# A change to a kernel

A Trainium2 kernel in raw Bass. Each change is traced through the code before it is run; then its result is given, and at the end why.

## The inputs

From the reference program:

~~~python
kernel_name = 'mk_gnn_resnorm_d4_gnn_r32_0ad430'
~~~

The reference program's inputs, by name, type and shape:

~~~text
x: float32 [3125, 128]
src: int32 [53125]
dst: int32 [53125]
edge_attr_20: float32 [53125, 20]
edge_attr_64: float32 [53125, 64]
edge_weight: float32 [53125]
L0_gnn_eps: float32 [4]
L0_gnn_W1: float32 [4, 32, 128]
L0_gnn_b1: float32 [4, 32]
L0_gnn_g1: float32 [4, 32]
L0_gnn_bt1: float32 [4, 32]
L0_gnn_W2: float32 [4, 32, 32]
L0_gnn_b2: float32 [4, 32]
L0_gnn_g2: float32 [4, 32]
L0_gnn_bt2: float32 [4, 32]
L0_gnn_W3: float32 [4, 128, 32]
L0_gnn_b3: float32 [4, 128]
L1_gnn_W1: float32 [128, 320]
L1_gnn_b1: float32 [128]
L1_gnn_W2: float32 [128, 128]
L1_gnn_b2: float32 [128]
L1_gnn_U1: float32 [128, 256]
L1_gnn_c1: float32 [128]
L1_gnn_U2: float32 [128, 128]
L1_gnn_c2: float32 [128]
L2_gnn_W1: float32 [3, 128, 256]
L2_gnn_W2: float32 [3, 256, 128]
L2_gnn_gamma: float32 [3, 256]
L2_gnn_beta: float32 [3, 256]
L2_gnn_t: float32 [3]
L3_gnn_W_in: float32 [128, 128]
L3_gnn_b_in: float32 [128]
L3_gnn_W_f: float32 [128, 20]
L3_gnn_b_f: float32 [128]
L3_gnn_W_out: float32 [128, 128]
L3_gnn_b_out: float32 [128]
~~~

## The kernel

This version passes the check below. Parts that the changes do not touch are left out, as marked.

~~~python
import numpy as np
import concourse.bass as bass
import concourse.mybir as mybir
from contextlib import ExitStack
F32, BF16, F16 = mybir.dt.float32, mybir.dt.bfloat16, mybir.dt.float16
I32, I16 = mybir.dt.int32, mybir.dt.int16
ALU = mybir.AluOpType
ACT = mybir.ActivationFunctionType
AX = mybir.AxisListType
N = 3125
E = 53125
D = 128
P = 125
NT = N // P
NC = E // P
CR = 85
CJ = NC // CR
WN = 20
NW = (N + WN - 1) // WN
F = 4
WG = 4
NG = (NW + WG - 1) // WG
WCOLS = NT * WN
WBASE = 512
NKEY = NW
SC = 4
KEPT = 9500
PW = 450
PIECES = [(j, j * PW, min(PW, N - j * PW)) for j in range((N + PW - 1) // PW)]
NP = len(PIECES)
ACT_P = [0, 2, 4]
DVE_P = [1, 3, 5, 6]
GL, GH = 4, 32
FE, FR = 64, 20
ROW = 24
ONE_C, RCUT_C, DST_C, SRC_C = 20, 21, 22, 23
AL, AH = 3, 256
EPS_MSG = 1e-7
EPS_BN = 1e-5
EPS_LN = 1e-5
BAND = 4.0
REACH = 11.0
LARGE = 32768.0
# ... lines 44 to 50 stand in the diff
EW, PAIR = 128, 2
PAIRS = -(-E // (PAIR * EW))
TP = PAIRS // 2
MW = 64
MT = -(-N // MW)
VISITS = PAIRS + MT - 1
KB, RING, LAG = 3, 4, 2
EDGE_VISITS, SLOTS, DEPTH = PAIRS + NT - 1, 8, 4
assert PAIRS == 2 * TP and VISITS == 256 and EDGE_VISITS % 8 == 0 and N - (MT - 1) * MW < MW
RW = 6
class Steps:
    def __init__(self, eng, sem, base=0, apart=False):
        self.eng, self.sem, self.base, self.n, self.apart = eng, sem, base, 0, apart
    def __call__(self, ins):
        self.n += 1
        ins.then_inc(self.sem, 1)
        self.eng.wait_ge(self.sem, self.base + self.n)
        if self.apart:
            self.eng.nop(nofuse=True)
class Words:
    def __init__(self, region, at=0, end=None):
        self.region, self.at, self.end = region, at, end or region.shape[1]
    def __call__(self, rows, cols, dt=F32):
        words = cols if dt in (F32, I32) else (cols + 1) // 2
        ap = self.region[:, self.at:self.at + words]
        self.at += words
        assert self.at <= self.end, (self.at, self.end)
        return (ap if dt == F32 else ap.bitcast(dt))[0:rows, 0:cols]
def build(nc, a, out):
    ctx = ExitStack()
    with ctx, nc.allow_non_contiguous_dma(reason="small columns"):
        used, held = {}, []
        def sem(name):
            used[name] = used.get(name, 0) + 1
            held.append(nc.alloc_semaphore(f"{name}_{used[name]}"))
            return held[-1]
        def phase(body, *args, **options):
            body(G, *args, **options)
            nc.clear_and_free_semaphores(held)
            held.clear()
            nc.all_engine_barrier()
        adj_all = ctx.enter_context(nc.sbuf_tensor("adj", [128, NT * N + WN - 5], F16))
        adj = adj_all[0:P, 0:NT * N].rearrange("p (s n) -> p s n", n=N)
        work = ctx.enter_context(nc.sbuf_tensor("work", [128, 4 * N], F32))
        extra = ctx.enter_context(nc.sbuf_tensor("extra", [128, 2048], F32))
        small = ctx.enter_context(nc.sbuf_tensor("small", [128, 1256], F32))
        ranges = ctx.enter_context(nc.sbuf_tensor("ranges", [1, RW], I32))
        ident = ctx.enter_context(nc.sbuf_tensor("ident", [128, 128], F32))
        pay = ctx.enter_context(nc.sbuf_tensor("pay", [P, 2 * SC * ROW], F32))
        ps = ctx.enter_context(nc.psum_tensor("ps", [128, 8, 512], F32))
        T = [work[:, k * N:(k + 1) * N] for k in range(4)]
        p_rows = nc.dram_tensor("p_rows", (N, D), F32, kind="Internal").ap()
        h_rows = nc.dram_tensor("h_rows", (N, D), F32, kind="Internal").ap()
        edge_rows = nc.dram_tensor("edge_rows", (PAIR * PAIRS * EW, ROW), F32, kind="Internal").ap()
        deg_row = nc.dram_tensor("deg_row", (1, N), F32, kind="Internal").ap()
        places = nc.dram_tensor("places", (P, NC), I32, kind="Internal").ap()
        over_d = nc.dram_tensor("over_d", (NC,), I32, kind="Internal").ap()
        x_kept = nc.dram_tensor("x_kept", (D, N), F32, kind="Internal").ap()
        G = dict(nc=nc, a=a, out=out, sem=sem, adj=adj, adj_all=adj_all[0:P, :], over_d=over_d, adj_words=adj_all[:, :].bitcast(F32), work=work, small=small, extra=extra,
                 ranges=ranges, ident=ident, ps=ps, T=T, p_rows=p_rows, h_rows=h_rows, edge_rows=edge_rows,
                 deg_row=deg_row, x_kept=x_kept, pay=pay, places=places)
        index = Words(work, KEPT)
        keep = dict(key_v=index(P, F * NW), low_v=index(P, F * NW), key_c=index(P, NC + 1), low_c=index(P, NC + 1),
                    over_n=index(1, 1, I32), over=index(1, NC, I32), place_i=index(P, NC, I32))
        phase(prepare, keep)
        phase(adjacency, keep)
        phase(gin)
        first = mlp_first(G)
        phase(layernorm, save_degree=True, early=first)
        phase(edge_mlp, first)
        phase(layernorm)
        phase(genconv)
        rows = interaction_store(G)
        phase(interaction, rows)
        phase(layernorm)
        phase(store)
def first_of_all(q):
    return isinstance(q, int) and q == 0
MAGIC = 12582912.0
def prepare(G, keep):
# ... lines 131 to 144 left out
    keys, keym, start, extra = w_(CR, 2 * NKEY), w_(CR, 2 * NKEY), w_(CR, NW), w_(CR, NW)
# ... lines 146 to 155 left out
    before, rest = w_(P, P, BF16), w_(P, P, BF16)
# ... lines 157 to 165 left out
    with nc.Block() as block:
# ... lines 167 to 175 left out
        def _(eng):
# ... lines 177 to 198 left out
            with eng.Fori(0, NB // 2) as i:
# ... lines 200 to 206 left out
        def _(eng):
# ... lines 208 to 212 left out
            with eng.Fori(0, NB // 2) as i:
# ... lines 214 to 217 left out
        def _(eng):
# ... lines 219 to 237 left out
            with eng.Fori(0, NB // 2) as i:
# ... lines 239 to 243 left out
        def _(eng):
# ... lines 245 to 334 left out
            with eng.Fori(1, NB // 2) as i:
# ... lines 336 to 344 left out
def adjacency(G, keep):
# ... lines 346 to 371 left out
    def groups(eng, body):
        with eng.Fori(0, (NG - 2) // 2) as i:
            body(i * 2, 0, WG)
            body(i * 2 + 1, 1, WG)
        body(NG - 2, 0, WG)
        body(NG - 1, 1, NW - (NG - 1) * WG)
    def listed(eng):
        return nc.s_assert_within(eng.value_load(over_n[0:1, 0:1], min_val=1, max_val=NC), 1, NC)
    with nc.Block() as block:
# ... lines 381 to 395 left out
        def _(eng):
# ... lines 397 to 400 left out
            def body(g, parity, n):
                for k in range(n):
                    if k % 2 == 0:
                        both = min(2, n - k)
                        eng.wait_ge(s_used, g * GV + (k + both - 1) * F + F)
                        at = low3[:, bass.ds(g * WG + k, both), :]
                        eng.tensor_tensor(lows4[:, k:k + both, :, :],
                                          iota3.unsqueeze(1).to_broadcast([P, both, P, F]),
                                          at.unsqueeze(2).to_broadcast([P, both, P, F]), ALU.is_equal)
                    for v in range(F):
                        if by_act(k, v):
                            continue
                        at = bass.ds(g * WG + (k + v * NW), 1)
                        eng.tensor_scalar(ring[k][v], code, key_v[:, at], None, ALU.is_equal).then_inc(s_code, 1)
            groups(eng, body)
# ... lines 416 to 418 left out
            with eng.Fori(0, count) as i:
# ... lines 420 to 434 left out
        def _(eng):
# ... lines 436 to 446 left out
            def body(g, parity, n):
                for k in range(n):
                    eng.wait_ge(s_used, g * GV + k * F + F + GV)
                    if k in BY_ACT and (not isinstance(g, int) or (g + 1) * WG + k < NW):
                        near(g + 1, k)
                    w = g * WG + k
                    cols = min(WN, N - w * WN) if isinstance(w, int) else WN
                    out = adj[:, :, w * WN:w * WN + cols] if isinstance(w, int) else adj[:, :, bass.ds(w * WN, cols)]
                    eng.activation(out, ps[0:P, parity * WG + k, 0:WCOLS].rearrange("p (s c) -> p s c", c=WN)[:, :, 0:cols],
                                   ACT.Copy).then_inc(s_kept, 1)
            groups(eng, body)
        @block.tensor
        def _(eng):
            for _ in range(GV):
                eng.nop(nofuse=True).then_inc(s_used, 1)
            def body(g, parity, n):
                for k in range(n):
                    eng.wait_ge(s_kept, g * WG + k + 1)
                    for v in range(F):
                        if by_act(k, v):
                            eng.wait_ge(s_near, g * GA + (BY_ACT.index(k) + 1))
                            eng.wait_ge(s_code, g * GD + hots_before(k, v))
                        else:
                            eng.wait_ge(s_code, g * GD + (hots_before(k, v) + 1))
                        eng.matmul(ps[0:P, parity * WG + k, 0:WCOLS], lows[k][:, v, :], ring[k][v],
                                   start=v == 0, stop=v == F - 1).then_inc(s_used, 1)
            groups(eng, body)
            eng.wait_ge(s_x, 1)
            count = listed(eng)
            with eng.Fori(0, count) as i:
                eng.wait_ge(s_x, i + 1)
                eng.matmul(ps[0:P, 0, 0:WCOLS], low_x, code_x, start=True, stop=True).then_inc(s_sum, 1)
def gin(G):
# ... lines 480 to 519 left out
    X, S = T[1], T[2]
# ... lines 521 to 541 left out
    with nc.Block() as block:
        @block.sync
        def _(eng):
# ... lines 545 to 560 left out
            with eng.Fori(1, GIN_TURNS) as q:
# ... lines 562 to 566 left out
        def _(eng):
# ... lines 568 to 571 left out
            with eng.Fori(0, GIN_TURNS) as q:
# ... lines 573 to 684 left out
        def _(eng):
# ... lines 686 to 701 left out
            for l in range(GL):
# ... lines 703 to 731 left out
                with eng.Fori(1, FULL) as i:
# ... lines 733 to 866 left out
    R = work[:, R_AT:4 * N]
# ... lines 868 to 907 left out
    deg, update = T[1][0:1, :], T[1]
# ... lines 909 to 912 left out
    READ = VISITS - 4
    def visits_of(eng, v, n):
        at = visit[0:1, max(v, 0):min(v + n, VISITS)]
# ... lines 916 to 1185 left out
            for j, c0, cw in PIECES:
                eng.matmul(ps[:, j, 0:cw], b2u, deg[:, c0:c0 + cw], start=False, stop=False, skip_group_check=True)
            eng.wait_ge(s_back, 16)
            for j, c0, cw in PIECES:
                eng.matmul(ps[:, j, 0:cw], u1a, x[:, c0:c0 + cw], start=False, stop=True,
                           skip_group_check=True).then_inc(s_u, 1)
            for j, c0, cw in PIECES:
                eng.wait_ge(s_uo, j + 1)
                eng.matmul(ps[:, j, 0:cw], u2, R[:, c0:c0 + cw], start=True, stop=True).then_inc(s_o, 1)
def genconv(G):
    nc, a, sem, small, ranges, ident, ps, adj, T, x_kept = (
        G[k] for k in ("nc", "a", "sem", "small", "ranges", "ident", "ps", "adj", "T", "x_kept"))
    pay, places, edge_rows = G["pay"], G["places"], G["edge_rows"]
    x, den = T[1], T[3]
    h1 = [T[2], T[3]]
    w2 = G["extra"][:, 0:2 * D].rearrange("p (k c) -> p k c", k=2)
    s_, x_, o_ = Words(small), Words(G["extra"]), Words(T[0])
    high_e = o_(P, 24 * D, F16)
    acc = o_(D, N, BF16)
    low_e = x_(P, 24 * D, F16)
    low_e_last, high_e_last = x_(P, D, F16), x_(P, D, F16)
    apart = x_(P, APART * D, F16)
    msg, msg_last = T[2][0:P, 0:(NT - 1) * D], x_(P, D)
    e = [s_(P, D) for _ in range(RINGS)]
    w1 = s_(D, AH)
    vec = s_(D, 4)
    t_all = s_(D, AL)
    logits, ext, lim, top, spread = (s_(D, n) for n in (2, 2, 3, 3, 1))
    minus_t, widest, narrow = s_(D, AL), s_(D, 1), s_(D, 1)
    shift_s = top[:, 0:1]
    before_f, steps_f, later = s_(1, 1), s_(1, 1), s_(D, 1)
    stats, mv, sd, scale, shift, tmp, epsc = (s_(D, n) for n in (12 * NP, 2, 1, 2, 2, 1, 1))
    greatest, eps_m = s_(D, NP), s_(D, 1)
    place = s_(P, 2 * SC, I32)
    spare = s_(PAIR * PAIRS * EW - E, ROW)
    pay3 = pay[:, :].rearrange("p (k f) -> p k f", f=ROW)
    SETS = range(2)
    TURNS = NC // (2 * SC)
    EACH = (TURNS - GIN_TURNS) // AL
    groups = [(g, range(4 * g, min(NT, 4 * g + 4))) for g in range((NT + 3) // 4)]
    NGR = len(groups)
    FROM = NT - APART
    ORDER = [(0, s) for s in range(NT)] + [(1, s) for s in range(FROM, NT)] + [(1, s) for s in range(FROM)]
    TILES = len(ORDER)
    assert TAIL[1] == APART and NGR <= NP and NT == 25 and groups[-1][1] == range(NT - 1, NT)
    X_ACT, X_DVE = [0, 2, 4, 6], [1, 3, 5]
    R_ACT, R_DVE = [0, 2, 4, 6], [1, 3, 5]
    M_ACT, M_DVE = [3, 4, 5, 6], [0, 1, 2]
    s_saved, s_t, s_w1, s_w2 = sem("x_saved"), sem("t_loaded"), sem("w1_loaded"), sem("w2_loaded")
    s_v, s_spread, s_top, s_band = sem("vector_step"), sem("spread_ready"), sem("spread_reduced"), sem("bands_ready")
    s_before, s_eps = sem("band_count_ready"), sem("message_floor_ready")
    s_y, s_e, s_w, s_hi, s_rest, s_lo = (sem(n) for n in ("exponent_ready", "exp_ready", "weighted_ready", "high_ready",
                                                          "rest_ready", "low_ready"))
    s_ma, s_mv = sem("messages_by_scalar"), sem("messages_by_vector")
    s_tr = sem("nodes_transposed")
    s_used, s_sum, s_read = sem("parts_used"), sem("piece_summed"), sem("piece_taken")
    s_shift, s_inv, s_weight, s_num = (sem(n) for n in ("shift_ready", "den_inverted", "weight_ready", "sums_weighted"))
    s_mask, s_more = sem("aggregate_marked"), sem("later_band")
    s_h1, s_h1o, s_var, s_sd, s_aff = (sem(n) for n in ("hidden_product", "hidden_read_out", "variance",
                                                        "deviation", "affine"))
    s_ra, s_rs, s_rv = sem("hidden_by_scalar"), sem("hidden_scaled"), sem("hidden_by_vector")
    s_acc, s_copied, s_max, s_scale = (sem(n) for n in ("aggregate_cleared", "x_copied", "piece_greatest",
                                                       "message_scale_ready"))
    s_spare, s_spared = sem("spare_rows_ready"), sem("spare_rows_written")
    s_pay, s_sc = [sem(f"edges_loaded_{b}") for b in "ab"], [sem(f"edges_scattered_{b}") for b in "ab"]
    s_x, s_xa, s_xv, s_back = (sem(n) for n in ("x_product", "x_by_scalar", "x_by_vector", "x_restored"))
    def first_band(eng, l):
        if l == 0:
            return 0
        eng.wait_ge(s_before, l)
        return eng.value_load(ranges[0:1, l * 2 + 1:l * 2 + 2], min_val=0, max_val=1 << 20)
    def band_count(eng, l):
        eng.wait_ge(s_band, l + 1)
        return eng.value_load(ranges[0:1, l * 2:l * 2 + 1], min_val=1, max_val=1 << 20)
    def x_ready(eng, l, j):
        if j in X_ACT:
            eng.wait_ge(s_xa, l * len(X_ACT) + X_ACT.index(j) + 1)
        else:
            eng.wait_ge(s_xv, l * len(X_DVE) + X_DVE.index(j) + 1)
    def steps(eng, first, end, body):
# ... lines 1266 to 1274 stand in the diff
        return high_e_last if isinstance(s, int) and s == NT - 1 else high_e[:, column(s)]
    def low_of_exp(s):
        return low_e_last if isinstance(s, int) and s == NT - 1 else low_e[:, column(s)]
    def low_of_sum(s):
        return high_of_exp(s)
    def high_of_sum(s):
        return apart[:, column(s - FROM)] if isinstance(s, int) and s >= FROM else low_of_exp(s)
    def part_of(p, s):
        return (high_of_exp, low_of_exp, low_of_sum, high_of_sum)[p](s)
    def of_node(s):
        return msg[:, s * D:(s + 1) * D] if s < NT - 1 else msg_last
    def of_group(g):
        return msg[:, g * 4 * D:(g + 1) * 4 * D] if g < NGR - 1 else msg_last
    with nc.Block() as block:
        @block.sync
        def _(eng):
            eng.dma_start(t_all, a["agg_t"].rearrange("(o l) -> o l", o=1).to_broadcast([D, AL])).then_inc(s_t, 16)
            eng.dma_start(x_kept[:, :], T[0]).then_inc(s_saved, 16)
            eng.wait_ge(s_spare, 2)
            eng.dma_start(edge_rows.rearrange("(p c) f -> p c f", p=EW)[E % EW:EW, PAIR * PAIRS - 1, :],
                          spare).then_inc(s_spared, 16)
            eng.wait_ge(s_spared, 16)
            def fill(q, b, n=SC):
                if not first_of_all(q):
                    eng.wait_ge(s_sc[b], q * (16 * SC))
                c = (q * 2 + b) * SC + GIN_TURNS * 2 * SC
                eng.dma_start(pay3[:, b * SC:b * SC + n, :], a["edge_pay"][bass.ds(c * P, n * P), :]
                              .rearrange("(k p) f -> p k f", p=P)).then_inc(s_pay[b], 16)
                eng.dma_start(place[:, b * SC:b * SC + n], places[:, bass.ds(c, n)]).then_inc(s_pay[b], 16)
            for b in SETS:
                fill(0, b)
            with eng.Fori(1, TURNS - GIN_TURNS) as q:
                for b in SETS:
                    fill(q, b)
            fill(TURNS - GIN_TURNS, 0, NC - TURNS * 2 * SC)
            eng.wait_ge(s_sc[0], 16 * ((TURNS - GIN_TURNS) * SC + NC - TURNS * 2 * SC))
            eng.wait_ge(s_sc[1], 16 * (TURNS - GIN_TURNS) * SC)
            eng.wait_ge(s_back, 16)
        @block.gpsimd
        def _(eng):
            def scatter(q, b, n=SC):
                eng.wait_ge(s_pay[b], q * 32 + 32)
                eng.nop(nofuse=True)
                for k in range(b * SC, b * SC + n):
                    eng.indirect_dma_start(edge_rows[:, :], bass.IndirectOffsetOnAxis(ap=place[:, k:k + 1], axis=0),
                                           pay[:, k * ROW:(k + 1) * ROW], None).then_inc(s_sc[b], 16)
            for l in range(AL):
                eng.wait_ge(s_spread, l + 1)
                eng.partition_all_reduce(top, lim, D, bass.bass_isa.ReduceOp.max).then_inc(s_top, 1)
                if l == 0:
                    eng.wait_ge(s_copied, 1)
                    eng.wait_ge(s_saved, 16)
                    eng.wait_ge(s_max, NP)
                    eng.wait_ge(s_tr, NGR)
                else:
                    eng.wait_ge(s_x, l * NP)
                eng.memset(acc, 0.0).then_inc(s_acc, 1)
                with eng.Fori(0, EACH) as i:
                    for b in SETS:
                        scatter(i + l * EACH, b)
            for q in range(AL * EACH, TURNS - GIN_TURNS):
                for b in SETS:
                    scatter(q, b)
            scatter(TURNS - GIN_TURNS, 0, NC - TURNS * 2 * SC)
        @block.vector
        def _(eng):
            step = Steps(eng, s_v)
            marked, relus = 0, 0
            for j, c0, cw in PIECES:
                eng.tensor_reduce(greatest[:, j:j + 1], T[0][:, c0:c0 + cw], axis=AX.X, op=ALU.max).then_inc(s_max, 1)
            eng.memset(epsc, EPS_BN)
            eng.memset(eps_m, EPS_MSG).then_inc(s_eps, 1)
            eng.memset(before_f, 0.0)
            eng.memset(spare[:, 0:SRC_C], 0.0).then_inc(s_spare, 1)
            eng.memset(spare.bitcast(I32)[:, SRC_C:ROW], N - 1).then_inc(s_spare, 1)
            step(eng.memset(ext[:, 1:2], 0.0))
            eng.wait_ge(s_t, 16)
            step(eng.tensor_scalar(minus_t, t_all, -1.0, None, ALU.mult))
            for l in range(AL):
                t_l = t_all[:, l:l + 1]
# ... lines 1355 to 1384 left out
                with eng.Fori(0, count) as b:
# ... lines 1386 to 1416 left out
                    def produce(n, end):
                        if n + 2 < end:
                            weighted(n + 2)
                        rest(n)
                        if n + 1 < end:
# ... lines 1422 to 1425 left out
                    def add_to_x(p, j, scale):
# ... lines 1427 to 1432 left out
                        eng.scalar_tensor_tensor(x[:, c0:c0 + cw], y, widest[:, 0:1], x[:, c0:c0 + cw],
                                                 ALU.mult, ALU.add).then_inc(s_read, 1)
# ... lines 1435 to 1445 left out
                    for j, c0, cw in PIECES:
                        y, w = sum_of(0, j)
                        eng.scalar_tensor_tensor(w, y, 1e-30, acc[:, c0:c0 + cw], ALU.max, ALU.add).then_inc(s_read, 1)
                    for n in range(NT, TILES):
                        produce(n, TILES)
                    eng.wait_ge(s_read, r * (4 * NP) + 2 * NP)
                    for j, c0, cw in PIECES:
                        y, w = sum_of(1, j)
                        eng.scalar_tensor_tensor(w, y, 1.0 / SPLIT, w, ALU.mult, ALU.add).then_inc(s_read, 1)
                    eng.wait_ge(s_read, r * (4 * NP) + 3 * NP)
# ... lines 1456 to 1492 left out
                affine(0)
                step(statistics(1, PIECES[2:]))
                gathered(1)
                affine(1)
                eng.wait_ge(s_aff, l * 2 + 2)
                for j in R_DVE:
                    h = h1[1][:, PIECES[j][1]:PIECES[j][1] + PIECES[j][2]]
                    eng.tensor_scalar(h, h, scale[:, 1:2], shift[:, 1:2], ALU.mult, ALU.add).then_inc(s_rs, 1)
                for j in R_DVE:
                    h = h1[1][:, PIECES[j][1]:PIECES[j][1] + PIECES[j][2]]
                    relus += 1
                    eng.wait_ge(s_rs, relus)
                    eng.tensor_scalar(h, h, 0.0, None, ALU.max).then_inc(s_rv, 1)
                if l + 1 < AL:
                    step(eng.tensor_copy(steps_f, ranges[0:1, l * 2:l * 2 + 1]))
                    step(eng.tensor_tensor(before_f, before_f, steps_f, ALU.add))
                    eng.tensor_copy(ranges[0:1, l * 2 + 3:l * 2 + 4], before_f).then_inc(s_before, 1)
                for j, c0, cw in PIECES:
                    if j in X_DVE:
                        eng.wait_ge(s_x, l * NP + j + 1)
                        eng.tensor_scalar(x[:, c0:c0 + cw], ps[:, j, 0:cw], 0.0, None, ALU.max).then_inc(s_xv, 1)
                    x_ready(eng, l, j)
                    if l + 1 < AL:
                        eng.tensor_reduce(greatest[:, j:j + 1], x[:, c0:c0 + cw], axis=AX.X, op=ALU.max).then_inc(s_max, 1)
        @block.scalar
        def _(eng):
            def relu(l, k, j):
                _, c0, cw = PIECES[j]
                eng.activation(h1[k][:, c0:c0 + cw], h1[k][:, c0:c0 + cw], ACT.Relu,
                               bias=shift[:, k:k + 1], scale=scale[:, k:k + 1]).then_inc(s_ra, 1)
            def load_first(l):
                eng.dma_start(w1, a["agg_w1"][:, l * AH:(l + 1) * AH]).then_inc(s_w1, 16)
                eng.dma_start(vec, a["agg_vec"][:, l * 4:(l + 1) * 4]).then_inc(s_w1, 16)
            eng.preload_act_table_set("exp_and_others")
            eng.activation(x, T[0], ACT.Copy).then_inc(s_copied, 1)
            load_first(0)
            eng.wait_ge(s_eps, 1)
            for l in range(AL):
                if l:
                    for g in M_ACT:
                        eng.wait_ge(s_tr, l * NGR + g + 1)
                        eng.activation(of_group(g), ps[0:P, g, 0:len(groups[g][1]) * D], ACT.Identity,
                                       bias=eps_m[0:P, :]).then_inc(s_ma, 1)
                before = first_band(eng, l)
                count = band_count(eng, l)
                eng.wait_ge(s_mv, len(M_ACT) + (l + 1) * len(M_DVE))
                if l:
                    eng.wait_ge(s_ma, l * len(M_ACT))
                with eng.Fori(0, count) as b:
                    r = b + before
                    def exponent(n):
                        if n == 0:
                            eng.wait_ge(s_lo, r * TILES + 1)
                        if n >= RINGS:
                            eng.wait_ge(s_lo, r * TILES + (n - RINGS + 2))
                        eng.activation(e[n % RINGS], of_node(ORDER[n][1]), ACT.Relu, bias=shift_s[0:P, :],
                                       scale=minus_t[0:P, l:l + 1]).then_inc(s_y, 1)
                    def exponential(n):
                        eng.wait_ge(s_y, r * TILES + (n + 1))
                        eng.activation(e[n % RINGS], e[n % RINGS], ACT.Exp, scale=-1.0).then_inc(s_e, 1)
                    def low(n):
                        q, s = ORDER[n]
                        eng.wait_ge(s_rest, r * TILES + (n + 1))
                        if n == 0:
                            eng.wait_ge(s_sum, r * (4 * NP) + 1)
                        if n == NT:
                            eng.wait_ge(s_sum, r * (4 * NP) + NP + 1)
                        eng.activation(low_of_sum(s) if q else low_of_exp(s), e[n % RINGS], ACT.Copy,
                                       scale=SPLIT).then_inc(s_lo, 1)
                    eng.wait_ge(s_shift, r + 1)
                    for n in range(4):
                        exponent(n)
                    for n in range(3):
                        exponential(n)
                    for n in range(TILES + 1):
                        if n + 4 < TILES:
                            exponent(n + 4)
                        if n + 3 < TILES:
                            exponential(n + 3)
                        if n:
                            low(n - 1)
                eng.preload_act_table_set("sqrt_and_others")
                bands = count + before
                eng.wait_ge(s_read, bands * (4 * NP) + 1)
                eng.dma_start(w2, a["agg_w2"][:, l * 2:l * 2 + 2, :]).then_inc(s_w2, 16)
                def read_out(k, pieces):
                    for j, c0, cw in pieces:
                        eng.wait_ge(s_h1, l * (2 * NP) + k * NP + j + 1)
                        eng.activation(h1[k][:, c0:c0 + cw], ps[:, j, 0:cw], ACT.Copy).then_inc(s_h1o, 1)
                def deviation(k):
                    eng.wait_ge(s_var, l * 2 + k + 1)
                    eng.activation(sd, mv[:, 1:2], ACT.Sqrt, bias=epsc).then_inc(s_sd, 1)
                read_out(0, PIECES)
                if l == AL - 1:
                    eng.dma_start(T[0], x_kept[:, :]).then_inc(s_back, 16)
                read_out(1, PIECES[0:5])
                deviation(0)
                read_out(1, PIECES[5:])
                eng.wait_ge(s_aff, l * 2 + 1)
                for j in range(NP - 1):
                    relu(l, 0, j)
                deviation(1)
                eng.preload_act_table_set("exp_and_others")
                relu(l, 0, NP - 1)
                eng.wait_ge(s_aff, l * 2 + 2)
                for j in R_ACT:
                    relu(l, 1, j)
                for j in X_ACT:
                    _, c0, cw = PIECES[j]
                    eng.wait_ge(s_x, l * NP + j + 1)
                    eng.activation(x[:, c0:c0 + cw], ps[:, j, 0:cw], ACT.Relu).then_inc(s_xa, 1)
                if l + 1 < AL:
                    load_first(l + 1)
        @block.tensor
        def _(eng):
            for s, n in ((s_sum, 1), (s_read, NP), (s_shift, 1), (s_lo, 1)):
                for _ in range(n):
                    eng.nop(nofuse=True).then_inc(s, 1)
            for l in range(AL):
                nodes = x if l else T[0]
                for g, each in groups:
                    if l:
                        for j in range(each[0] * P // PW, ((each[-1] + 1) * P - 1) // PW + 1):
                            x_ready(eng, l - 1, j)
                        x_ready(eng, l - 1, g)
                    for i, s in enumerate(each):
                        ins = eng.transpose(ps[0:P, g, i * D:(i + 1) * D], nodes[:, s * P:(s + 1) * P], ident[:, :])
                    ins.then_inc(s_tr, 1)
                before = first_band(eng, l)
                if l:
                    eng.wait_ge(s_ma, l * len(M_ACT))
                eng.wait_ge(s_mv, (l + 1) * len(M_DVE) + len(M_ACT))
                count = band_count(eng, l)
                with eng.Fori(0, count) as b:
                    r = b + before
                    def ready(p, s):
                        at = s if p < 2 else s + (NT + APART)
                        eng.wait_ge(*((s_hi, r * TILES + (at + 1)) if p in (0, 3) else (s_lo, r * TILES + (at + 2))))
                    def product(p, s, j, last):
                        _, c0, cw = PIECES[j]
                        first = isinstance(s, int) and s == 0
                        if first:
                            eng.wait_ge(s_read, r * (4 * NP) + (p * NP + j + 1))
                        if isinstance(s, int):
                            cols = adj[:, s, c0:c0 + cw]
                        else:
                            cols = adj[:, bass.ds(s, 1), c0:c0 + cw].rearrange("p o c -> p (o c)")
                        ins = eng.matmul(ps[:, j, 0:cw], part_of(p, s), cols, start=first, stop=last,
                                         skip_group_check=True)
                        if last:
                            ins.then_inc(s_sum, 1)
                        return ins
                    for p in range(4):
                        by_piece = NT - TAIL[p]
                        if HEAD[p]:
                            ready(p, HEAD[p] - 1)
                            for j in range(NP):
                                for s in range(HEAD[p]):
                                    product(p, s, j, False)
                        def tile(s):
                            ready(p, s)
                            for j in range(NP):
                                ins = product(p, s, j, False)
                            if p == 1:
                                ins.then_inc(s_used, 1)
                        steps(eng, HEAD[p], by_piece, tile)
                        ready(p, NT - 1 if p < 2 else FROM - 1)
# ... lines 1660 to 1662 left out
                bands = count + before
                for k in range(2):
                    for j, c0, cw in PIECES:
                        if k == 0:
                            eng.wait_ge(s_read, bands * (4 * NP) + (j + 1))
# ... lines 1668 to 1704 left out
    at = queue * half
# ... lines 1706 to 1719 left out
    S = free(D, N)
# ... lines 1721 to 1755 left out
        at = visit[0:1, max(v, 0):min(v + n, EDGE_VISITS)]
# ... lines 1757 to 2081 left out
    r.update(gin_w2=blocks.reshape(D, GL * D), gin_w3=strips.reshape(D, 4 * D))
# ... lines 2083 to 2085 left out
    r.update(mlp_w1a=w1[:D], mlp_w1b=w1[D:2 * D], mlp_w1e=w1[2 * D:], mlp_b1=i["L1_gnn_b1"],
             mlp_w2=i["L1_gnn_W2"], mlp_b2=i["L1_gnn_b2"], mlp_u1a=u1[:D], mlp_u1b=u1[D:],
             mlp_c1=i["L1_gnn_c1"], mlp_u2=i["L1_gnn_U2"].T, mlp_c2=i["L1_gnn_c2"])
    gb = np.stack([i["L2_gnn_gamma"].reshape(AL, 2, D), i["L2_gnn_beta"].reshape(AL, 2, D)], axis=1)
    r.update(agg_w1=i["L2_gnn_W1"].transpose(1, 0, 2).reshape(D, AL * AH),
             agg_w2=i["L2_gnn_W2"].reshape(AL * 2, D, D).transpose(1, 0, 2),
             agg_vec=gb.transpose(3, 0, 1, 2).reshape(D, AL * 4), agg_t=i["L2_gnn_t"])
    r.update(int_w_in=i["L3_gnn_W_in"].T, int_b_in=i["L3_gnn_b_in"], int_w_f=i["L3_gnn_W_f"].T,
             int_b_f=i["L3_gnn_b_f"], int_w_out=i["L3_gnn_W_out"].T, int_b_out=i["L3_gnn_b_out"])
# ... lines 2095 to 2106 left out
~~~

## The check

Each version is built for the chip and then run in the instruction-level simulator with its race detector on. The run must end, and the outputs must be finite and agree with the reference within bounds. A version can fail by a data race, a semaphore race, a deadlock, NaN or inf, wrong values, a read of memory that it has not written, or a refusal by the build. The simulator fills memory that was never written with NaN and refuses most reads of bytes that still belong to an earlier tile.

## Change 1, to the kernel above

~~~diff
--- before.py
+++ after.py
@@ -44,7 +44,7 @@
 SPLIT = 2048.0
 GRID = 768.0
 RINGS, APART = 6, 4
-HEAD, TAIL = [0, 0, 6, 6], [6, 4, 6, 6]
+HEAD, TAIL = [0, 0, 6, 0], [6, 4, 6, 25]
 MARKS = [10, 11, 12, 13, 14, 15, 16]
 GIN_TURNS = 22
 LOG2 = float(np.log(2.0))
@@ -1266,9 +1266,10 @@
         at = first + (end - first) % 4
         for s in range(first, at):
             body(s)
-        with eng.Fori(0, (end - at) // 4) as i:
-            for j in range(4):
-                body(i * 4 + (at + j))
+        if end > at:
+            with eng.Fori(0, (end - at) // 4) as i:
+                for j in range(4):
+                    body(i * 4 + (at + j))
     def column(s):
         return slice(s * D, (s + 1) * D) if isinstance(s, int) else bass.ds(s * D, D)
     def high_of_exp(s):
~~~

### Trace

1. The diff, in order. Hunk 1: `HEAD[3]` goes from 6 to 0 and `TAIL[3]` from 6 to 25. This touches the tensor queue's order for pass `p == 3` over PSUM banks 0 to 6, the readers of `low_e` and `apart`, and waits on `s_hi` and `s_read`. Hunk 2: the `Fori` in `steps` is emitted only if `end > at`.

2. Constants. NT = 25, APART = 4, FROM = 21, NP = 7 (3125 columns by 450). `ORDER` holds 25 + 4 + 21 = 50 entries, so TILES = 50. `assert TAIL[1] == APART` still holds at 4.

3. Does hunk 2 alter the other passes? p=0 runs 0..19: at = 3, four trips of four. p=1 runs 0..21: at = 1, five trips. p=2 runs 6..19: at = 7, three trips. All keep the loop. For p=3, `by_piece = NT - TAIL[p]` = 0, at = 0 and end = 0, so neither body nor loop is emitted, and no zero-trip loop remains.

4. Pass 3 by hand. `if HEAD[p]:` is false. `steps` emits nothing. Then `ready(p, NT - 1 if p < 2 else FROM - 1)` gives ready(3, 20): at = 20 + 29 = 49, a wait for `s_hi >= 50r + 50`. The following three lines are left out; they must finish tiles `by_piece`..24 per piece, since nothing printed covers 19..24 for the old p=3 or supplies the `last` that raises `s_sum`. Read that way, each piece j now takes s = 0..24.

5. Is every operand present under that one wait? `high_of_sum(s)` is `apart` for 21..24 and `low_e` for 0..20. In `ORDER` the second half has 21..24 at positions 25..28 and 0..20 at 29..49, so `s_hi` at 50r + 50 covers all 25. The old waits were weaker prefixes of this one, so nothing is read early.

6. Does the stronger wait close a cycle? The vector queue takes sum 0, then runs `for n in range(NT, TILES): produce(n, TILES)`, and only afterwards reads `sum_of(1, j)` under the printed waits. Production of the high parts may wait for p=1 tiles through `s_used`, raised only `if p == 1`: 21 per band, unchanged and earlier on the tensor queue. The scalar queue's low(25) needs `s_sum >= 28r + 8`, which is all of p=0. No printed producer needs a p=3 matmul of the same band. The cycle is not there.

7. Is a bank overwritten before it is read? `product` with s = 0 waits for `s_read >= 28r + 21 + j + 1`. The priming gives 7, p=0 and p=1 reads 14 more, and piece j of p=2 the last j + 1. At r=0, j=0 that is 22 and at j=6 it is 28; at r=1 it is 50 and 56. The first product is still a Python integer 0, so the wait and `start=first` are both present in the by-piece form. Piece j+1 may be accumulating while vector reads bank j, but the banks differ. The read of p=3 piece j follows `s_sum`.

8. Accumulation. Each piece has its own 2 KiB bank, 450 fp32 = 1800 bytes. The Trainium skill's PSUM page says a first matmul clears written bits over its bank and quadrants; one start at s=0 and 24 adds per bank form one complete group. Old interleaving across banks and new runs within a bank give the same tile order 0..24 and the same sum.

9. Can the next band overwrite an operand still being read by p=3? p=3 now reads `low_e` for piece 6 until its end, where tile 0 formerly was consumed earlier. Scalar low(0) of band r+1 waits for `s_sum >= 28(r+1) + 1`: priming plus all 28 pieces, so every p=3 matmul is complete. `apart` is rewritten by the second half of r+1, whose sums depend on `s_lo` of r+1, later still. `high_e` is not an operand of p=3; its reuse follows p=2, which is untouched. The vector's own gating lines (1386 to 1416) are left out, but their printed counters keep their per-band totals.

10. Counts at the end: `s_sum` gains 7 in p=3, `s_used` none, as before. `bands` waits after the loop, `bands * 28 + j + 1`, are reached alike. The slice `low_e[:, column(s)]` with integer s ≤ 20 ends at 2688, within 24·128 = 3072. Matmul operands keep fp16 and 125 partitions.

11. Weighing. The change only reorders pass 3 behind full readiness. The riskiest access is the late read of `low_e` tile 0 for piece 6, closed by `eng.wait_ge(s_sum, r * (4 * NP) + 1)` in `low`. The forecast is that the check is passed, with the unseen by-piece lines as the remaining doubt.

Verdict before the run: it passes the check (chance of passing: 90 in 100).

### Result

The version failed with a data race.

~~~text
RaceCondition: Single-core race (core 0)
WRITE(extra) without proper synchronization with prior op READ(extra) which is PE instruction #3404, but this WRITE is only synchronized with PE instructions through #3378. The current op is SDMA packets on HWDGE queue of Activation (qActDynamicHW) engines 0,1,2,3,4,5,6,7,8,9,10,11,12,13,14,15 (#7 on engine 0).
Prior Instruction I-35178 :  PE Matmult wait:S[piece_taken_1]>=R[PE_tmp_35175] out=[dt.float32@ps_set+1024:[[4096, 128], [1, 450]]] in=[dt.float16@adj_set+900:[[78140, 125], [1, 450]], dt.float16@extra_set:[[4096, 125], [1, 128]]] start_tensor_calc=True stop_tensor_calc=False tile_size=(128, 128) tile_position=(0, 0) 
Current Instruction I-32941 : ACT DMACopy wait:S[piece_taken_1]>=R[Activation_tmp_32938] out=[dt.float32@extra_set:[[2048, 128], [1, 256]]] in=[dt.float32@agg_w2_set:[[768, 128], [1, 256]]] queue=qActDynamicHW mode=Copy oob_is_err=True cce_op=AluOpType.bypass single_packet=False ant_dge_precooked=True  update:S[w2_loaded_1]+=16
~~~

## Trying a fix

The DMA of `agg_w2` into `extra` is ordered only after PE #3378, while PE #3404 still reads offset 0 there. `w2` is `extra[:, 0:2 * D]`, 256 words, the same bytes as fp16 tiles 0 to 3 of `low_e`. #3404 writes bank 2 (`ps`+1024) with `adj`+900: p=3, piece 2, s=0. The load waits for `bands * 28 + 1`: 7 primed, 28 per earlier band, 21 from passes 0 to 2, and one p=3 read. `HEAD[3] = 6` had put tiles 0 to 5 of every piece before that read. With `HEAD[3] = 0`, pieces 1 to 6 read them later; #3404 is 26 past #3378, likely piece 0's end plus piece 1's 25 matmuls. The load needs all NP reads; moving its wait keeps the new order.

~~~diff
--- before.py
+++ after.py
@@ -1575,5 +1575,5 @@
                 eng.preload_act_table_set("sqrt_and_others")
                 bands = count + before
-                eng.wait_ge(s_read, bands * (4 * NP) + 1)
+                eng.wait_ge(s_read, bands * (4 * NP) + NP)
                 eng.dma_start(w2, a["agg_w2"][:, l * 2:l * 2 + 2, :]).then_inc(s_w2, 16)
                 def read_out(k, pieces):
~~~

The count 28 * bands + 7 is reached exactly when the vector queue has read piece 6 of the last p=3, whose sum follows all its matmuls, so no reader of `low_e` remains. Those vector reads need nothing that the scalar queue does after this wait, so no cycle appears. The first hidden products need `w1`, not `w2`. The other printed waits on p=3 guard single banks or the whole sum. Left-out vector and by-piece lines remain the doubt. Chance of passing: 91 in 100.

The patched version passed the check.

The run confirms the new wait under the check; the patched version was not run on a chip. It cures the fault. "The load needs all NP reads" is too strong: it needs only the p=3 matmuls that read tiles 0 to 3 of `low_e`, the last of them in piece 6, and a wait for `s_sum >= bands * 28 + 1` would prove those too. The patch gives up the load's overlap with the reads of pieces 1 to 6, and `read_out(0, PIECES)`, behind it, waits too. What the first hidden products need rests on left-out lines, and so does the order of the by-piece matmuls, as far as the message does not show it.

## Why change 1 failed

Bytes that two names share may be overwritten only after the last read under either name, and a counted wait proves only what the order of the queues, and the waits passed on the way, put before that count. Before the change, the head loop ran piece by piece over the early tiles before any piece was finished, so the first p=3 read, which follows the first p=3 sum, protected the load. A chip would be harmed: the DMA could replace tiles before the matmuls read them.

The trace in hindsight. Step 9 is where the trace failed. It asked whether the late reads of `low_e` could be overwritten, but tested only the writers of the next band. It never asked who else writes those bytes, though `s_, x_, o_ = Words(small), Words(G["extra"]), Words(T[0])` shows where `low_e` is cut and `w2 = G["extra"][:, 0:2 * D]` takes the start of the same region. Step 10 looked at the wait after the loop only on the tensor queue and missed the scalar queue's `+ 1`. Step 11 then named the right tile but closed it with a wait that does not govern the `w2` load. Step 7's counts hold; carried one read further, they show that in p=3 the failing version's wait proves piece 0 alone.

To carry over. When a loop is reordered so that an operand is read until later, list every tensor cut from the same region, across all queues, and recount what each wait before an overwrite proves under the new order.
